# A change to a kernel

A Trainium2 kernel in raw Bass. Each change is traced through the code before it is run; then its result is given, and at the end why.

## The inputs

The reference program's inputs, by name, type and shape:

~~~text
x: float32 [2048, 256]
adj: float32 [2048, 2048]
L0_gnn_weight: float32 [256, 256]
L0_gnn_bias: float32 [256]
L0_gnn_node_w: float32 [256, 1]
L0_gnn_edge_w: float32 [256, 256]
L1_gnn_W_sa: float32 [256, 256]
L1_gnn_a_sa: float32 [1, 512]
L1_gnn_W_gcnb: float32 [256, 256]
L1_gnn_b_gcnb: float32 [256]
L1_gnn_Wa: float32 [1, 512]
L1_gnn_ba: float32 [1]
L1_gnn_Wb: float32 [1, 512]
L1_gnn_bb: float32 [1]
L2_gnn_weight: float32 [256, 256]
L3_gnn_W1: float32 [256, 512]
L3_gnn_b1: float32 [512]
L3_gnn_W2: float32 [512, 512]
L3_gnn_b2: float32 [512]
L3_gnn_W3: float32 [512, 256]
L3_gnn_b3: float32 [256]
~~~

## The kernel

This version passes the check below. Parts that the changes do not touch are left out, as marked.

~~~python
from contextlib import ExitStack
import numpy as np
import concourse.bass as bass
from concourse import mybir
F32 = mybir.dt.float32
F32R = mybir.dt.float32r
BF16 = mybir.dt.bfloat16
F16 = mybir.dt.float16
ALU = mybir.AluOpType
ACT = mybir.ActivationFunctionType
AX_X = mybir.AxisListType.X
RMAX = bass.bass_isa.ReduceOp.max
RADD = bass.bass_isa.ReduceOp.add
HI, LO = 0, 1
class Chain:
    def __init__(self, eng, sem):
        self.eng, self.sem, self.base, self.n = eng, sem, 0, 0
    def link(self, ins):
        ins.then_inc(self.sem, 1)
# ... lines 20 to 34 left out
def build(nc, x_in, adj_in, w0_in, b0_in, node_in, edge_in, wsa_in, asa_in, wg_in, bg_in,
          wa_in, ba_in, wb_in, bb_in, wl2_in, W1_in, b1_in, W2_in, b2_in, W3_in, b3_in, out):
    N, D = x_in.shape
    HID = W1_in.shape[1]
    P = 128
    T = N // P
    KD = D // P
    KH = HID // P
    CB = 512
    B = N // CB
    TB = CB // P
    HALF = N // 2
    BIG = 2.0 ** 53
    FAR = 1.0e38
    EPS = 1e-5
    SLOPE = 0.01
    XS = 2048.0
    TOP = 16384.0
# ... lines 53 to 58 stand in the diff
    AHEAD = 3
    STORED = T - TB
    ORDER = [t for k in range(TB) for t in (STORED + k, 3 * k, 3 * k + 1, 3 * k + 2)]
    ROW_BANK = (2, 3, 0, 1)
    P0 = [(what, b, f) for what, b in (("turn", 0), ("turn", 1), ("h", 0), ("turn", 2), ("h", 1), ("turn", 3), ("h", 2),
                                       ("h", 3)) for f in range(KD)]
# ... lines 65 to 71 stand in the diff
    TURN_BANK = (4, 5, 6, 6, 6, 7, 6, 6)
    AGG_EARLY = 8
    AGG_FIRST = (2, 2, 1, 1, 1, 1)
# ... lines 75 to 77 left out
    def banks_kept(t, last):
        return sum(len(kept_banks(r)) for r in range(t)) + sum(c <= last for c in kept_banks(t))
# ... lines 80 to 87 left out
                first_at[r, c] = at
        return first_at
    KEPT_FIRST = kept_places()
# ... lines 91 to 96 stand in the diff
        return v.rearrange("(a n) -> a n", a=1).to_broadcast([P, v.shape[0]])
    ctx = ExitStack()
    with ctx:
# ... lines 100 to 103 left out
        def sem(name):
            return ctx.enter_context(nc.semaphore(name))
        before = ExitStack()
# ... lines 107 to 110 left out
        before = ExitStack()
# ... lines 112 to 117 left out
        before = ExitStack()
        adjb = sb(before, "adjb", [P, AB, N], BF16)
        before.close()
        x16 = sb(ctx, "x16", [P, 2, T, D], F16)
        ident = sb(ctx, "ident", [P, P])
        identb = sb(ctx, "identb", [P, P], F16)
# ... lines 124 to 142 left out
        ROOM_B = KD * (2 * D + 6)
# ... lines 144 to 148 left out
        wgx = in_room(0, KD, D + 2)
        scr = in_room(KD * (D + 2), D)
        w16 = in_room(KD * (D + 2), KD * (D + 4)).bitcast(F16).rearrange("p (a k n) -> p a k n", a=2, k=KD)
        wsx = in_room(ROOM_B, KD, D + 4)
        arow = in_room(ROOM_B + KD * (D + 4), 2 * D)
        rowb = [in_room(first, N // 2).bitcast(BF16) for first in (ROOM_B, 0)]
# ... lines 155 to 162 left out
        fill = sb(lay0, "fill", [P, 2, N], BF16)
# ... lines 164 to 196 left out
        H = pair(lay1, "H", [P, T, D + 2])
# ... lines 198 to 231 left out
        ps = ctx.enter_context(nc.psum_tensor("ps", [P, 8, CB], F32))
        def bank(n, cols=CB):
            return ps[:, n, 0:cols]
        def agg_bank(layer, b, f):
            return 4 + f + (2 * (b % 2) if layer else 0)
        def bank16(n):
            return ps[:, n, :].bitcast(F16)
# ... lines 239 to 244 stand in the diff
            slot = t if t < STORED else t + AHEAD
            return G[:, slot, :].bitcast(F16)[:, part * HID + c0:part * HID + c0 + cols]
# ... lines 247 to 253 stand in the diff
        const_ready = sem("const_ready")
        w_ready = sem("w_ready")
# ... lines 256 to 262 left out
        adjT_landed = [sem(f"adjT_landed{k}") for k in range(AB)]
        row_landed, row_turned = ([sem(f"{name}{k}") for k in range(2)] for name in ("row_landed", "row_turned"))
        fill_ready, exp_done = sem("fill_ready"), sem("exp_done")
        p_hi, p_lo, sup_hi, sup_lo = sem("p_hi"), sem("p_lo"), sem("sup_hi"), sem("sup_lo")
        PT_landed = [sem(f"PT_landed{part}") for part in (HI, LO)]
        pv_mm, pv_read, xb_ready = sem("pv_mm"), sem("pv_read"), sem("xb_ready")
        y_normed = sem("y_normed")
# ... lines 270 to 274 left out
        conv_hi, conv_lo = sem("conv_hi"), sem("conv_lo")
# ... lines 276 to 298 left out
        def _(sp):
            x_tiles = x_in.rearrange("(t p) d -> p t d", p=P)
            sp.dma_start(x[:, 0:2, :], x_tiles[:, 0:2, :]).then_inc(x_first, 16)
            for c in range(B):
                tiles = slice(TB * c if c else 2, TB * c + TB)
                sp.dma_start(x[:, tiles, :], x_tiles[:, tiles, :]).then_inc(x_landed[c], 16)
                if c == 0:
                    sp.dma_start(we[:, :, :], w_tiles(edge_in)).then_inc(we_landed, 16)
# ... lines 307 to 319 stand in the diff
                sp.dma_start_transpose(adjT[:, 0, :, t * P:(t + 1) * P], adjb[:, t, :]).then_inc(adjT_landed[t], 16)
            def turn_later(t):
                k = ROW_AT[t]
                sp.wait_ge(row_landed[k], 16 * rows_at(k, t))
                sp.dma_start_transpose(adjT[:, t // TB, :, t % TB * P:(t % TB + 1) * P], rowb[k]) \
                    .then_inc(row_turned[k], 16)
            def turn_p(t, part):
                sp.wait_ge((p_hi, p_lo)[part], 2 * t + 2)
                wait_from(sp, pv_mm, t - 2)
                sp.dma_start_transpose(PT(part, t), (ph, pl)[part][:, :]).then_inc(PT_landed[part], 16)
            for t in range(AB):
# ... lines 331 to 334 left out
            sp.wait_ge(e_mm, B * T)
            for t in (TB, TB + 1):
                turn_later(t)
            sp.wait_ge(xb_ready, T)
            sp.dma_start(brow[:, :], vec_row(bg_in)).then_inc(bias1_landed, 16)
            for t in range(TB + 2, T):
                if t == 2 * TB:
                    sp.wait_ge(pv_mm, T)
                turn_later(t)
            for k in range(2):
                sp.wait_ge(row_turned[k], 16 * rows_at(k, T - 1))
            sp.dma_start(wlf[:, :, :], w_tiles(wl2_in)).then_inc(wt2_landed, 16)
            sp.wait_ge(l1_done, 4)
            sp.dma_start(W1f[:, :, :], w_tiles(W1_in)).then_inc(wh_landed, 16)
            sp.wait_ge(w_ready, 3)
            sp.dma_start(W2f[:, :, :], w_tiles(W2_in)).then_inc(wh_landed, 16)
            sp.dma_start(b1c[:, :], b1_in.rearrange("(k p) -> p k", p=P)).then_inc(wh_landed, 16)
            sp.dma_start(b2c[:, :], b2_in.rearrange("(k p) -> p k", p=P)).then_inc(wh_landed, 16)
            sp.dma_start(brow[:, :], vec_row(b3_in)).then_inc(wh_landed, 16)
            sp.wait_ge(h1_done, 4)
            sp.dma_start(W3f[:, :, :], w_tiles(W3_in)).then_inc(w3_landed, 16)
            with sp.Fori(0, T // 2) as i:
                for u in range(2):
                    sp.wait_ge(y_normed, 3 * T + 2 * i + u + 1)
                    sp.dma_start(out[bass.ds((2 * i + u) * P, P), :], ob[:, u, :]).then_inc(o_stored[u], 16)
            for u in range(2):
                sp.wait_ge(o_stored[u], 16 * (T // 2))
        @block.gpsimd
        def _(pool):
            own = Chain(pool, pool_own)
            for m in (ident, identb):
                own.link(nc.gpsimd.memset(m[:, :], 0.0))
                nc.gpsimd.affine_select(out=m[:, :], in_=m[:, :], compare_op=ALU.not_equal, fill=1.0, base=0,
# ... lines 368 to 380 left out
            def place_row0():
                pool.wait_ge(s_kept, banks_kept(1, -1))
                pool.wait_ge(p0_mm, P0_GROUPS)
                for c in range(1, B):
# ... lines 385 to 405 stand in the diff
                if t == TB:
                    pool.wait_ge(w16_ready, 1)
# ... lines 408 to 410 left out
                else:
                    pool.wait_ge(row_turned[k], 16 * (rows_at(k, t) - 1))
# ... lines 413 to 424 stand in the diff
                if t >= T - 3:
                    conv_high(t)
# ... lines 427 to 430 left out
            def add_diagonal(b):
                pool.wait_ge(tm_ready, 2 * PAIRS * (b + 1))
                pool.wait_ge(agg_mm, KD * (b + 1))
                for k in range(TB):
                    nc.gpsimd.tensor_tensor(own_tile(b, k), own_tile(b, k), identb[:, :], ALU.add).then_inc(diag_added, 1)
            def take_diagonal(b):
                pool.wait_ge(agg_mm, KD * (B + b + 1))
                for k in range(TB):
                    nc.gpsimd.tensor_tensor(own_tile(b, k), own_tile(b, k), identb[:, :], ALU.subtract) \
                        .then_inc(diag_gone, 1)
            own.link(nc.gpsimd.tensor_scalar(dinv[:, :], deg[:, :], 1.0 / BIG, N + 1.0, ALU.mult, ALU.add))
# ... lines 442 to 484 left out
        def _(pe):
            mm = nc.tensor.matmul
            def project(to, s, cols, w, width, tiles=None):
                tiles = tiles or range(KD)
                for k in tiles:
                    for a, b in ((HI, HI), (HI, LO), (LO, HI)):
                        ins = mm(to, s[a][:, k, cols], w[b][:, k, 0:width],
# ... lines 492 to 495 left out
            def group0(n):
# ... lines 497 to 499 left out
                if n < P0_SUP:
                    what, b, f = P0[n]
                    if what == "turn":
                        for k in range(TB):
                            if k % 2 == 0:
                                pe.wait_ge(x_landed[b] if b or k else x_first, 16)
                            ins = nc.tensor.transpose(ps[:, to, k * P:(k + 1) * P],
                                                      x[:, b * TB + k, f * P:(f + 1) * P], ident[:, :])
                    else:
                        pe.wait_ge(we_ready, 1)
                        pe.wait_ge(p0_lo, P0.index(("turn", b, KD - 1)) + 1)
                        for k in range(KD):
                            for p, q in ((HI, HI), (HI, LO), (LO, HI)):
                                ins = mm(bank(to), wes[p][:, k, f * P:(f + 1) * P], xT0[q][:, k, b * CB:(b + 1) * CB],
                                         start=(k == 0 and (p, q) == (HI, HI)), stop=(k == KD - 1 and p == LO))
                else:
                    t = n - P0_SUP
                    pe.wait_ge(w_ready, 1)
                    ins = project(bank(to, D + 2), xT0, slice(t * P, (t + 1) * P), w0s, D + 2)
                ins.then_inc(p0_mm, 1)
# ... lines 520 to 522 left out
            def scores(t):
# ... lines 524 to 527 left out
                for c in range(B):
                    if t == 0:
                        pe.wait_ge(p0_lo, P0.index(("h", c, KD - 1)) + 1)
                    if c % 2 == 0:
                        wait_from(pe, e_read, 2 * (t - 1) + c // 2 + 1)
                    for m in range(TB * c, min(own, TB * c + TB)):
                        ins = nc.tensor.transpose(ps[:, c, (m - TB * c) * P:(m - TB * c + 1) * P],
                                                  kept[:, kept_at(m, t), :], ident[:, :])
                    first, last = max(own, TB * c), TB * c + TB
                    for k in range(KD) if first < last else ():
                        for p, q in ((HI, HI), (HI, LO), (LO, HI)):
                            ins = mm(ps[:, c, (first - TB * c) * P:CB],
                                     hT[p][:, k, t * P:(t + 1) * P], hT[q][:, k, first * P:last * P],
                                     start=(k == 0 and (p, q) == (HI, HI)), stop=(k == KD - 1 and p == LO))
                    ins.then_inc(e_mm, 1)
# ... lines 543 to 552 left out
            def weighted(t):
                u = t % 2
                wait_from(pe, pv_read, t - 1)
                for part in (HI, LO):
                    pe.wait_ge(PT_landed[part], 16 * (t + 1))
                for jt in range(T):
                    if t == 0 and jt % TB == 0:
                        pe.wait_ge(sup_lo, jt // TB + 1)
                    for part, c0 in ((HI, 0), (HI, D), (LO, 0)):
                        ins = mm(bank(6 + u, D), PT(part, t)[:, jt, :], sup[:, jt, c0:c0 + D],
                                 start=(jt == 0 and (part, c0) == (HI, 0)), stop=(jt == T - 1 and part == LO))
                ins.then_inc(pv_mm, 1)
            for n in range(P0_SUP):
                group0(n)
            scores(0)
            for n in range(P0_SUP, P0_GROUPS):
# ... lines 569 to 575 stand in the diff
                    weighted(SUMMED[t])
            def turn16(g):
                to = TURN_BANK[g]
# ... lines 579 to 586 left out
                    pe.wait_ge(t16_read, max(n for n in range(g) if TURN_BANK[n] == to) + 1)
                for i in range(2):
                    for part in (HI, LO):
# ... lines 590 to 596 stand in the diff
                    pe.wait_ge(w16_ready, 1)
                    pe.wait_ge(e_read, 2 * T)
                if g >= 2:
                    pe.wait_ge(p1_hi, 2 * g - 2)
                    pe.wait_ge(p1_lo, 2 * g - 2)
                    pe.wait_ge(ex_made, g - 1)
                pe.wait_ge(t16_read, g + 1)
                for t in (2 * g, 2 * g + 1):
                    for k in range(KD):
                        for p, q in ((HI, HI), (HI, LO), (LO, HI)):
                            ins = mm(bank(t % 4, D + 4), turned16(t, p, k), w16[:, q, k, :],
                                     start=(k == 0 and (p, q) == (HI, HI)), stop=(k == KD - 1 and p == LO))
                ins.then_inc(p1_mm, 1)
            def left_row(b):
# ... lines 611 to 617 left out
                for k in range(TB):
                    ins = nc.tensor.transpose(ps[:, 6 if b == 2 else 7, k * P:(k + 1) * P],
                                              ex[:, b * TB + k, 1:2].to_broadcast([P, P]), ident[:, :])
                ins.then_inc(sl_mm, 1)
            def aggregate_tiles(layer, b, f, jts):
                for jt in jts:
                    if jt == 0:
                        n = layer * B + b
                        if n == B + 1:
                            pe.wait_ge(g_ev, B * TB)
                        else:
                            wait_from(pe, agg_lo, (n - 1 if n <= B else n - 2) * KD + f + 1)
# ... lines 630 to 636 stand in the diff
                        ins.then_inc(agg_mm, 1)
            def aggregate(layer, b, f):
                aggregate_tiles(layer, b, f, range(T))
            def agg_early(*jts):
                for jt in jts:
                    if jt == 0:
                        pe.wait_ge(t16_read, 2)
                        for k in range(AB):
                            pe.wait_ge(adjT_landed[k], 16)
                    for f in range(KD):
                        aggregate_tiles(0, 0, f, (jt,))
# ... lines 648 to 655 stand in the diff
                turn16(g + 1)
                if g > 1:
                    project16(g)
# ... lines 659 to 661 left out
            project16(TURNS - 1)
            agg_early(TURNS - 2, TURNS - 1)
            left_row(1)
            def attend(b, pair):
                pe.wait_ge(es_lo, b * PAIRS + pair + 1)
                for jt in (2 * pair, 2 * pair + 1):
                    for k in range(TB):
                        if jt == 0 and b:
                            pe.wait_ge(z_ready, (b - 1) * TB + k + 1)
                        for p, q in ((HI, HI), (HI, LO), (LO, HI)):
                            ins = mm(bank(k, D + 2), es[p][:, (b * T + jt) % RE, k * P:(k + 1) * P], H[q][:, jt, :],
                                     start=(jt == 0 and (p, q) == (HI, HI)), stop=(jt == T - 1 and p == LO))
                ins.then_inc(e_used, 1)
            def neighbours(b):
                pe.wait_ge(agg_lo, (b + 1) * KD)
                for k in range(TB):
                    project(bank(G_BANK[k], D + 2), agg, slice(k * P, (k + 1) * P), wgs, D + 2).then_inc(g_mm, 1)
# ... lines 679 to 703 left out
            def out2(b):
                pe.wait_ge(w_ready, 3)
                for k in range(TB):
# ... lines 707 to 709 left out
                    project(bank(k, D), agg, slice(k * P, (k + 1) * P), wls, D).then_inc(o2_mm, 1)
# ... lines 711 to 721 left out
            def hidden1(b):
                pe.wait_ge(agg_lo, (2 * B + b + 1) * KD)
                for o in range(KH):
                    pe.wait_ge(h_f, 2 + b * KH + o - 1)
                    for k in range(KD):
                        for p, q in ((HI, HI), (HI, LO), (LO, HI)):
                            ins = mm(bank(o % 2), W1s[p][:, k, o * P:(o + 1) * P], agg[q][:, k, :],
                                     start=(k == 0 and (p, q) == (HI, HI)), stop=(k == KD - 1 and p == LO))
                    ins.then_inc(h_mm, 1)
            def rows(b, ws, width, last=False, uncounted=0, tiles=range(TB)):
                for k in tiles:
# ... lines 733 to 738 left out
                    for o in range(KH):
                        if k == 0:
                            pe.wait_ge(h_lo, 2 + b * KH + o + 1)
                        for p, q in ((HI, HI), (HI, LO), (LO, HI)):
                            ins = mm(bank(to, width), hh[p][:, o, k * P:(k + 1) * P], ws[q][:, o, :],
                                     start=(o == 0 and (p, q) == (HI, HI)), stop=(o == KH - 1 and p == LO))
                    ins.then_inc(r_mm, 1)
# ... lines 746 to 760 left out
            def hidden2(b, o):
                pe.wait_ge(h_f, 2 + (B + b - 1) * KH + o + 1)
                for jt in range(T):
                    for part in (HI, LO):
                        ins = mm(bank(4 + o), g16(jt, part, o * P, P), adj(b, jt),
                                 start=(jt == 0 and part == HI), stop=(jt == T - 1 and part == LO))
                ins.then_inc(h_mm, 1)
            for i, jt in enumerate(ORDER):
                pe.wait_ge(c3_lo, i + 1)
                for o in range(KH):
                    for part in (HI, LO):
                        ins = mm(bank(4 + o), g16(jt, part, o * P, P), adj(0, jt),
                                 start=(i == 0 and part == HI), stop=(i == T - 1 and part == LO))
                    if i == T - 1:
                        ins.then_inc(h_mm, 1)
# ... lines 776 to 781 left out
            for o in range(KH):
                pe.wait_ge(h_lo, 2 + (2 * B - 1) * KH + o + 1)
                for k in range(TB):
                    if o == 0 and k < 2:
                        pe.wait_ge(r_copied, 2 + (2 * B - 1) * TB + k - 1 - TB)
                    for p, q in ((HI, HI), (HI, LO), (LO, HI)):
                        ins = mm(bank(ROW_BANK[k], D), hh[p][:, o, k * P:(k + 1) * P], W3s[q][:, o, :],
                                 start=(o == 0 and (p, q) == (HI, HI)), stop=(o == KH - 1 and p == LO))
                    if o == KH - 1:
                        ins.then_inc(r_mm, 1)
            pe.drain().then_inc(h2_done, 1)
            for i, jt in enumerate(ORDER):
                pe.wait_ge(c3_lo, T + i + 1)
                for k in range(TB):
                    for part in (HI, LO):
                        ins = mm(bank(4 + k, D), adjT[:, 0, jt, k * P:(k + 1) * P], f16[:, jt, part * D:part * D + D],
                                 start=(i == 0 and part == HI), stop=(i == T - 1 and part == LO))
                    if i == T - 1:
                        ins.then_inc(o3_mm, 1)
            def out3(b, k):
                if not isinstance(b, int):
                    pe.wait_ge(o3_read, TB * b + k - TB + 1)
                for jt in range(T):
                    for part in (HI, LO):
                        ins = mm(bank(k, D), adjT[:, bass.ds(b, 1), jt, k * P:(k + 1) * P].rearrange("p a c -> p (a c)"),
                                 f16[:, jt, part * D:part * D + D], start=(jt == 0 and part == HI),
                                 stop=(jt == T - 1 and part == LO))
                ins.then_inc(o3_mm, 1)
# ... lines 810 to 815 left out
        def _(act):
# ... lines 817 to 819 left out
            run = nc.scalar.activation
            def group0(n):
                act.wait_ge(p0_mm, n + 1)
                if n < P0_SUP:
                    what, b, f = P0[n]
                    to = (xT0 if what == "turn" else hT)[HI][:, f, b * CB:(b + 1) * CB]
                    run(to, bank(4 + n % 4), ACT.Copy).then_inc(p0_hi, 1)
# ... lines 827 to 836 stand in the diff
                    first = max(TB * c, t + 1)
                    act.wait_ge(e_mm, B * t + c + 1)
                    at = kept_at(t, first)
                    to = kept[:, at:at + TB * c + TB - first, :].rearrange("p a b -> p (a b)")
                    run(to if t else em[:, 1, c * CB:c * CB + CB], ps[:, c, (first - TB * c) * P:CB], ACT.Copy) \
                        .then_inc(s_kept, 1)
            def exp_row(t):
                act.wait_ge(e_maxed, t + 1)
                run(em[:, t % 2, :], em[:, t % 2, :], ACT.Exp, bias=negm[:, t:t + 1], accum_out=Z[:, t:t + 1]) \
                    .then_inc(exp_done, 1)
            def p_high(t):
                wait_from(act, PT_landed[HI], 16 * t)
                act.wait_ge(exp_done, t + 1)
                for h in range(2):
                    cols = slice(h * HALF, (h + 1) * HALF)
                    if t:
                        act.wait_ge(p_lo, 2 * t - 1 + h)
                    run(ph[:, cols], em[:, t % 2, cols], ACT.Copy, scale=TOP).then_inc(p_hi, 1)
# ... lines 855 to 866 left out
            def support_high(c):
                part0 = slice(c * T // TB, (c + 1) * T // TB)
                run(sup[:, part0, 0:D], supf[:, part0, :], ACT.Copy, scale=g1[:, 2:3]).then_inc(sup_hi, 1)
# ... lines 870 to 875 left out
            run(nl[:, :], nl[:, :], ACT.Exp, bias=nst[:, 2:3], accum_out=nst[:, 3:4]).then_inc(node_exp, 1)
            for c in range(1, TB):
                support_high(c)
            def conv_high(tiles):
                for t in tiles:
# ... lines 881 to 887 stand in the diff
            p_high(1)
            for t in range(2, T):
# ... lines 890 to 899 left out
            def turned_read(g):
# ... lines 901 to 904 left out
                run(xT16[:, g % KEPT, :], bank16(TURN_BANK[g]), ACT.Copy).then_inc(t16_read, 1)
            def projected(g):
                act.wait_ge(p1_mm, g + 1)
                two, at = slice(2 * g, 2 * g + 2), 2 * (g % 2)
                own.link(run(vj[:, two, :], ps[:, at:at + 2, D:D + 1], ACT.Exp, scale=gw[:, 4:5]))
                for i in range(2):
                    t = 2 * g + i
                    run(H[HI][:, t, 0:D], bank(at + i, D), ACT.Copy, scale=vj[:, t, :]).then_inc(p1_hi, 1)
            def column(first, last):
                run(H[HI][:, first:last, D:D + 1], vj[:, first:last, :], ACT.Copy).then_inc(H_ready, 1)
            def left_row(b):
                act.wait_ge(sl_mm, b + 1)
                run(slrow[:, b * CB:(b + 1) * CB], bank(6 if b == 2 else 7), ACT.Copy).then_inc(sl_read, 1)
            def agg_high(layer, b, f):
                act.wait_ge(agg_mm, (layer * B + b) * KD + f + 1)
                run(agg[HI][:, f, :], bank(agg_bank(layer, b, f)), ACT.Copy, scale=1.0 / XS).then_inc(agg_hi, 1)
            def edge_exp(b, pair):
# ... lines 922 to 924 left out
                own.link(run(es[HI][:, s, :], tm[:, s, :], ACT.Exp, scale=SLOPE - 1.0))
                run(tm[:, s, :], tm[:, s, :], ACT.Exp, scale=SLOPE - 1.0).then_inc(ef_ready, 1)
            def gates(b):
                act.wait_ge(g_ev, (b + 1) * TB)
                run(gate[:, :, :], gate[:, :, :], ACT.Tanh, scale=0.5).then_inc(gate_tanh, 1)
            def gated(b):
                act.wait_ge(gate_ready, b + 1)
                for k in range(TB):
                    run(g4[:, k, :], g4[:, k, :], ACT.Copy, scale=gate[:, k, 1:2]).then_inc(gated_ready, 1)
            def sigmoid(b, k):
                m = b * TB + k
                act.wait_ge(z_ready, m + 1)
                own.link(run(z[:, k, :], z[:, k, :], ACT.Tanh, scale=0.5))
                act.wait_ge(y_normed, T + m - 1)
# ... lines 939 to 945 stand in the diff
                        sigmoid(b - 1, pair - DEEP)
                    edge_exp(b, pair)
# ... lines 948 to 959 left out
                    edge_exp(b + 1, 1)
                    edge_exp(b + 1, 2)
# ... lines 962 to 968 stand in the diff
                turned_read(g + 1)
                if g > 1:
# ... lines 971 to 981 left out
            run(wi[:, :], ex[:, :, 1], ACT.Exp, scale=SLOPE).then_inc(w_exp, 1)
# ... lines 983 to 995 left out
            def relu2(b, tiles=range(TB)):
                for k in tiles:
# ... lines 998 to 1000 left out
                    run(xb[:, k % 2, :], bank(k, D), ACT.Relu, scale=dinv[:, bass.ds(n, 1)]).then_inc(relu_ready, 1)
# ... lines 1002 to 1015 left out
            for f, s in ((W1f[:, :, :], W1s), (W2f, W2s)):
                run(s[HI][:, :, :], f, ACT.Copy).then_inc(wp_hi, 1)
# ... lines 1018 to 1020 left out
            def hidden(b, o, frm, bias, scale):
# ... lines 1022 to 1025 left out
                run(hf[:, o % 2, :], bank(frm), ACT.Relu, bias=bias[:, o:o + 1], scale=scale).then_inc(h_f, 1)
            def rows(b, to, first, width, tiles=range(TB)):
                for k in tiles:
                    act.wait_ge(r_mm, b * TB + k + 1)
                    run(tile(to, b * TB + k + first), bank(2 + k % 2, width), ACT.Copy).then_inc(r_copied, 1)
# ... lines 1031 to 1044 left out
            for jt in ORDER:
# ... lines 1046 to 1048 left out
                else:
                    if jt >= AHEAD:
                        act.wait_ge(c3_lo, ORDER.index(jt - AHEAD) + 1)
                    frm = G[:, jt + AHEAD, :]
                run(g16(jt, HI), frm, ACT.Copy, scale=g1[:, 2:3]).then_inc(c3_hi, 1)
# ... lines 1054 to 1062 left out
            for jt in ORDER:
# ... lines 1064 to 1068 left out
                run(f16[:, jt, 0:D], frm, ACT.Copy, scale=g1[:, 2:3]).then_inc(c3_hi, 1)
            act.drain().then_inc(h2_done, 1)
        @block.vector
        def _(dve):
# ... lines 1073 to 1075 left out
            tt, stt, ts = nc.vector.tensor_tensor, nc.vector.scalar_tensor_tensor, nc.vector.tensor_scalar
# ... lines 1077 to 1081 left out
            def normed(m, u, to):
                dve.wait_ge(rstd_ready, m + 1)
                ts(to, y[:, u, :], mv[:, u, 0:1], rstd[:, u, 1:2], ALU.subtract, ALU.mult).then_inc(y_normed, 1)
# ... lines 1085 to 1093 left out
            for n, (what, b, f) in enumerate(P0):
                if n == P0_SUP - 2:
                    dve.wait_ge(w0_landed, 48)
# ... lines 1097 to 1100 left out
                parts, cols = (xT0 if what == "turn" else hT), slice(b * CB, (b + 1) * CB)
                low(parts[LO][:, f, cols], bank(4 + n % 4), parts[HI][:, f, cols]).then_inc(p0_lo, 1)
# ... lines 1103 to 1107 left out
            def masked_max(t, u, h):
# ... lines 1109 to 1112 left out
                cols = slice(h * HALF, (h + 1) * HALF)
# ... lines 1114 to 1116 left out
            def p_low(t, u):
                wait_from(dve, PT_landed[LO], 16 * t)
                for h in range(2):
                    dve.wait_ge(p_hi, 2 * t + h + 1)
                    cols = slice(h * HALF, (h + 1) * HALF)
                    stt(pl[:, cols], em[:, u, cols], TOP, ph[:, cols], ALU.mult, ALU.subtract).then_inc(p_lo, 1)
            def final0(t, u):
# ... lines 1124 to 1129 left out
                stt(y[:, u, :], bank(6 + u, D), rowf[:, u, 2:3], xb[:, u, :], ALU.mult, ALU.add).then_inc(pv_read, 1)
                dve.wait_ge(pv_read, t + 1)
                moments(u)
            def maxima(t, u):
                dve.wait_ge(fill_ready, t + 1)
# ... lines 1135 to 1139 left out
                ts(negm[:, t:t + 1], mx[:, u, 0:1], mx[:, u, 1:2], -1.0, ALU.max, ALU.mult).then_inc(e_maxed, 1)
            def weight_products():
                dve.wait_ge(wt1_landed, 7 * 16)
                for k in range(KD):
                    for g, c in ((0, D), (1, 0)):
                        own.link(nc.vector.tensor_tensor_reduce(
                            out=scr, in0=wsx[:, k, 0:D], in1=arow[:, c:c + D], scale=1.0, scalar=0.0,
                            op0=ALU.mult, op1=ALU.add, accum_out=wsx[:, k, D + g:D + g + 1]))
                nc.vector.tensor_reduce(gw[:, 0:1], wsx.rearrange("p a b -> p (a b)"), AX_X, ALU.max,
                                        apply_absolute_value=True).then_inc(wsmax_ready, 1)
            def weight_parts():
                dve.wait_ge(wsmax_all, 1)
                own.link(nc.vector.reduce_max(gw[:, 1:2], bank(4, P), AX_X))
                own.link(ts(gw[:, 3:4], gw[:, 1:2], 1e-30, 1.0 / TOP, ALU.max, ALU.mult))
                own.link(nc.vector.reciprocal(gw[:, 2:3], gw[:, 3:4]))
                own.link(ts(gw[:, 3:4], gw[:, 3:4], 1.0 / XS, None, ALU.mult))
                own.link(ts(gw[:, 4:5], gw[:, 3:4], -SLOPE, None, ALU.mult))
                own.link(ts(w16[:, HI, :, :], wsx, gw[:, 2:3], None, ALU.mult))
                stt(w16[:, LO, :, :], wsx, gw[:, 2:3], w16[:, HI, :, :], ALU.mult, ALU.subtract) \
                    .then_inc(w16_ready, 1)
            def conv_first(tiles):
                for t in tiles:
# ... lines 1162 to 1168 stand in the diff
                dve.wait_ge(p1_hi, 2 * g + 2)
                ts(ex[:, two, :], ps[:, at:at + 2, D:D + 4], gw[:, 3:4], None, ALU.mult).then_inc(ex_made, 1)
                for i in range(2):
                    t = 2 * g + i
                    stt(H[LO][:, t, 0:D], bank(at + i, D), vj[:, t, :], H[HI][:, t, 0:D].bitcast(F32),
                        ALU.mult, ALU.subtract).then_inc(p1_lo, 1)
# ... lines 1175 to 1198 left out
            own.link(nc.vector.reduce_max(nst[:, 1:2], bank(4, P), AX_X))
            ts(nst[:, 2:3], nst[:, 1:2], -1.0, None, ALU.mult).then_inc(node_neg, 1)
            def support_low(c):
                part0 = slice(c * T // TB, (c + 1) * T // TB)
                dve.wait_ge(sup_hi, c + 1)
                stt(sup[:, part0, D:2 * D], supf[:, part0, :], g1[:, 2:3], sup[:, part0, 0:D], ALU.mult, ALU.subtract) \
# ... lines 1205 to 1209 left out
            own.link(nc.vector.reduce_sum(nst[:, 4:5], ps[:, 4, P:2 * P], AX_X))
            own.link(nc.vector.reciprocal(nst[:, 3:4], nst[:, 4:5]))
            own.link(ts(nst[:, 3:4], nst[:, 3:4], g1[:, 3:4], 1.0 / TOP, ALU.mult, ALU.mult))
# ... lines 1213 to 1221 stand in the diff
            p_low(T - 3, 1)
            dve.wait_ge(p_lo, 2 * T - 4)
# ... lines 1224 to 1235 left out
            for part in (HI, LO):
                own.link(nc.vector.memset(H[part][:, :, D + 1:D + 2].bitcast(F32), 0.0))
# ... lines 1238 to 1249 left out
            def gate_parts():
                split(wgx, wgs)
# ... lines 1252 to 1256 left out
                ts(dsc[:, :], dinv[:, :], XS, None, ALU.mult).then_inc(dsc_ready, 1)
                dve.wait_ge(w_exp, 1)
                own.link(ts(wi[:, :], wi[:, :], EPS, None, ALU.mult))
            def agg_low(layer, b, f):
                dve.wait_ge(agg_hi, (layer * B + b) * KD + f + 1)
                stt(agg[LO][:, f, :], bank(agg_bank(layer, b, f)), 1.0 / XS, agg[HI][:, f, :].bitcast(F32),
                    ALU.mult, ALU.subtract).then_inc(agg_lo, 1)
# ... lines 1264 to 1286 left out
            def make_gates(b):
                dve.wait_ge(gate_tanh, b + 1)
                ts(gate[:, :, :], gate[:, :, :], 0.5, 0.5, ALU.mult, ALU.add).then_inc(gate_ready, 1)
# ... lines 1290 to 1311 left out
            def block1(b):
# ... lines 1313 to 1332 left out
                if not last:
                    edge_scores(b + 1, 1)
                    edge_low(b + 1, 1)
# ... lines 1336 to 1342 stand in the diff
            dve.wait_ge(ex_made, 6)
            dve.wait_ge(sl_read, 1)
            edge_scores(0, 0)
# ... lines 1346 to 1424 left out
            for i, jt in enumerate(ORDER):
                dve.wait_ge(c3_hi, i + 1)
                frm = bank(ROW_BANK[jt - STORED], HID) if jt >= STORED else G[:, jt + AHEAD, :]
                stt(g16(jt, LO), frm, g1[:, 2:3], g16(jt, HI), ALU.mult, ALU.subtract).then_inc(c3_lo, 1)
# ... lines 1429 to 1478 left out
~~~

## The check

Each version is built for the chip and then run in the instruction-level simulator with its race detector on. The run must end, and the outputs must be finite and agree with the reference within bounds. A version can fail by a data race, a semaphore race, a deadlock, NaN or inf, wrong values, a read of memory that it has not written, or a refusal by the build. The simulator fills memory that was never written with NaN and refuses most reads of bytes that still belong to an earlier tile.

## Change 1, to the kernel above

~~~diff
--- before.py
+++ after.py
@@ -53,6 +53,8 @@
     RE = 6
     DEEP = RE // 2
     AB = 4
+    ROOMED = (4, 5)
+    PRODUCTS, BOUND, SPLIT = 6, 8, 9
     PAIRS = T // 2
     G_BANK = (6, 7, 4, 5)
     AGG_TILES = (4, 3, 3, 2, 2, 2)
@@ -65,7 +67,7 @@
     P0_SUP = len(P0)
     P0_GROUPS = P0_SUP + T
     TURNS, GROUP, KEPT = T // 2, 4 * KD * P, 3
-    LATER_LOADED = {9: 4}
+    LATER_LOADED = {10: 4}
     PLACES = 75
     SUMMED = {t: t - 2 if t < TB - 1 else t - 3 for t in range(2, T) if t != TB - 1}
     HIGH_ROUND = {T - 4: range(0, 2), T - 3: range(2, 6), T - 2: range(6, 10)}
@@ -91,6 +93,10 @@
     assert [KEPT_FIRST[0, c] for c in range(1, B)] == [TB * c - TB for c in range(1, B)]
     def kept_at(t, c):
         return KEPT_FIRST[t, c // TB] + c - max(c // TB * TB, t + 1)
+    def adj_slot(t):
+        return t if t < AB else AB + ROOMED.index(t) if t in ROOMED else (t - 2) % AB
+    def adj_signals(t):
+        return 16 * sum(adj_slot(r) == adj_slot(t) for r in range(t + 1))
     def w_tiles(w):
         return w.rearrange("(k p) n -> p k n", p=P)
     def vec_row(v):
@@ -239,6 +245,8 @@
         def turned16(t, part, k):
             q = (t % 2 * 2 + part) * KD + k
             return xT16[:, t // 2 % KEPT, q * P:(q + 1) * P]
+        def adj_row(t):
+            return rowb[ROOMED.index(t)] if t in ROOMED else adjb[:, adj_slot(t), :]
         def adj(b, jt):
             return adjT[:, bass.ds(b, 1), jt, :].rearrange("p a c -> p (a c)")
         def g16(t, part, c0=0, cols=HID):
@@ -247,7 +255,7 @@
         f16 = x16[:, :, :, :].rearrange("p a t d -> p (a t d)").rearrange("p (t c) -> p t c", t=T)
         x_first, x_landed = sem("x_first"), [sem(f"x_landed{c}") for c in range(B)]
         we_landed, we_ready = sem("we_landed"), sem("we_ready")
-        w0_landed, adj_landed = sem("w0_landed"), [sem(f"adj_landed{k}") for k in range(AB)]
+        w0_landed, adj_landed = sem("w0_landed"), [sem(f"adj_landed{k}") for k in range(AB + len(ROOMED))]
         bias1_landed = sem("bias1_landed")
         wt1_landed, wt2_landed = sem("wt1_landed"), sem("wt2_landed")
         wh_landed, w3_landed = sem("wh_landed"), sem("w3_landed")
@@ -307,13 +315,7 @@
             sp.dma_start(w0x[:, :, 0:D], w_tiles(w0_in)).then_inc(w0_landed, 16)
             sp.dma_start(w0x[:, :, D:D + 1], w_tiles(node_in)).then_inc(w0_landed, 16)
             sp.dma_start(brow[:, :], vec_row(b0_in)).then_inc(w0_landed, 16)
-            sp.dma_start(wsx[:, :, 0:D], w_tiles(wsa_in)).then_inc(wt1_landed, 16)
-            sp.dma_start(arow, asa_in.to_broadcast([P, 2 * D])).then_inc(wt1_landed, 16)
-            sp.dma_start(wgx[:, :, 0:D], w_tiles(wg_in)).then_inc(wt1_landed, 16)
-            for g, (w, b) in enumerate(((wa_in, ba_in), (wb_in, bb_in))):
-                cols = w.rearrange("a (s k p) -> p s k a", s=2, p=P)
-                sp.dma_start(wgx[:, :, D + g:D + g + 1], cols[:, 0, :, :]).then_inc(wt1_landed, 16)
-                sp.dma_start(wsx[:, :, D + 2 + g:D + 3 + g], cols[:, 1, :, :]).then_inc(wt1_landed, 16)
+            for g, b in enumerate((ba_in, bb_in)):
                 sp.dma_start(bab[:, 0, g:g + 1], vec_row(b)).then_inc(bias1_landed, 16)
             def turn_adj(t):
                 sp.wait_ge(adj_landed[t], 16)
@@ -385,21 +387,33 @@
                     nc.gpsimd.tensor_copy(kept[:, TB * c - TB:TB * c, :].rearrange("p a b -> p (a b)"),
                                           em[:, 1, c * CB:c * CB + CB]).then_inc(row0_placed, 1)
             def load_adj(t):
-                if t >= AB:
-                    if t < AB + TB:
-                        pool.wait_ge(adjT_landed[t % AB], 16)
-                    pool.wait_ge(fill_ready, t - AB + 1)
-                nc.gpsimd.dma_start(adjb[:, t % AB, :], adj_in[t * P:(t + 1) * P, :]).then_inc(adj_landed[t % AB], 16)
+                slot = adj_slot(t)
+                if t > ROOMED[-1]:
+                    if t < 2 * AB + 2:
+                        pool.wait_ge(adjT_landed[slot], 16)
+                        pool.wait_ge(fill_ready, t - AB - 1)
+                    else:
+                        pool.wait_ge(fill_ready, t - AB + 1)
+                nc.gpsimd.dma_start(adj_row(t), adj_in[t * P:(t + 1) * P, :]).then_inc(adj_landed[slot], 16)
+            def load_weights():
+                pool.wait_ge(fill_ready, ROOMED[-1] + 1)
+                nc.gpsimd.dma_start(wsx[:, :, 0:D], w_tiles(wsa_in)).then_inc(wt1_landed, 16)
+                nc.gpsimd.dma_start(arow, asa_in.to_broadcast([P, 2 * D])).then_inc(wt1_landed, 16)
+                nc.gpsimd.dma_start(wgx[:, :, 0:D], w_tiles(wg_in)).then_inc(wt1_landed, 16)
+                for g, w in enumerate((wa_in, wb_in)):
+                    cols = w.rearrange("a (s k p) -> p s k a", s=2, p=P)
+                    nc.gpsimd.dma_start(wgx[:, :, D + g:D + g + 1], cols[:, 0, :, :]).then_inc(wt1_landed, 16)
+                    nc.gpsimd.dma_start(wsx[:, :, D + 2 + g:D + 3 + g], cols[:, 1, :, :]).then_inc(wt1_landed, 16)
             pool.wait_ge(x_first, 16)
             for c in range(B):
                 pool.wait_ge(x_landed[c], 16)
             pool.wait_ge(w0_landed, 48)
-            for t in range(AB + 1):
+            for t in range(ROOMED[-1] + 2):
                 load_adj(t)
             bias_x(0, 0, pv_read)
             bias_x(1, 1, pv_read)
             place_row0()
-            for t in range(AB + 1, 2 * AB):
+            for t in range(ROOMED[-1] + 2, 2 * AB + 2):
                 load_adj(t)
             def load_later(t):
                 k = ROW_AT[t]
@@ -413,12 +427,14 @@
                 nc.gpsimd.dma_start(rowb[k], adj_in[t * P:(t + 1) * P, :]).then_inc(row_landed[k], 16)
             def conv_high(t):
                 pool.wait_ge(y_normed, t + 1)
-                nc.gpsimd.tensor_scalar(x16[:, HI, t, :], x[:, t, :], XS, None, ALU.mult).then_inc(conv_hi, 1)
+                nc.gpsimd.tensor_scalar(x16[:, 1 - HI, t, :], x[:, t, :], XS, None, ALU.mult).then_inc(conv_hi, 1)
             for t in range(T):
                 norm_factor(t, t % 2)
                 if t + 2 < T:
                     bias_x(t + 2, t % 2, pv_read)
-                if t + 2 * AB < T:
+                if t == 1:
+                    load_weights()
+                if 2 <= t < T - 2 * AB:
                     load_adj(t + 2 * AB)
                 if t in LATER_LOADED:
                     load_later(LATER_LOADED[t])
@@ -569,7 +585,7 @@
                 group0(n)
             for t in range(1, T):
                 scores(t)
-                if t == 6:
+                if t == BOUND:
                     pe.wait_ge(wsmax_ready, 1)
                     nc.tensor.transpose(bank(4, P), gw[:, 0:1].to_broadcast([P, P]), ident[:, :]).then_inc(wsmax_all, 1)
                 if t in SUMMED:
@@ -590,7 +606,7 @@
                         for k in range(KD):
                             q = (2 * i + part) * KD + k
                             ins = nc.tensor.transpose(bank16(to)[:, q * P:(q + 1) * P],
-                                                      x16[:, part, 2 * g + i, k * P:(k + 1) * P], identb[:, :])
+                                                      x16[:, 1 - part, 2 * g + i, k * P:(k + 1) * P], identb[:, :])
                 ins.then_inc(t16_mm, 1)
             def project16(g):
                 if g == 0:
@@ -630,7 +646,7 @@
                     if f == 0 and isinstance(b, int) and b == 0:
                         pe.wait_ge(conv_lo, layer * T + jt + 1)
                     for part in (HI, LO):
-                        ins = mm(bank(agg_bank(layer, b, f)), x16[:, part, jt, f * P:(f + 1) * P],
+                        ins = mm(bank(agg_bank(layer, b, f)), x16[:, 1 - part, jt, f * P:(f + 1) * P],
                                  adj(b, jt), start=(jt == 0 and part == HI),
                                  stop=(jt == T - 1 and part == LO))
                     if jt == T - 1:
@@ -648,8 +664,8 @@
             weighted(T - 3)
             turn16(0)
             turn16(1)
+            project16(0)
             weighted(T - 2)
-            project16(0)
             project16(1)
             weighted(T - 1)
             for g in range(1, TURNS - 1):
@@ -827,10 +843,10 @@
                 else:
                     run(supf[:, n - P0_SUP, :], bank(4 + n % 4, D), ACT.Copy).then_inc(p0_hi, 1)
             def make_fill(t):
-                act.wait_ge(adj_landed[t % AB], 16 * (t // AB + 1))
+                act.wait_ge(adj_landed[adj_slot(t)], adj_signals(t))
                 if t >= 2:
                     act.wait_ge(e_read, 2 * (t - 1))
-                run(fill[:, t % 2, :], adjb[:, t % AB, :], ACT.Copy, scale=BIG, bias=-BIG,
+                run(fill[:, t % 2, :], adj_row(t), ACT.Copy, scale=BIG, bias=-BIG,
                     accum_out=deg[:, t:t + 1]).then_inc(fill_ready, 1)
             def keep_row(t, banks=range(B)):
                 for c in (c for c in kept_banks(t) if c in banks):
@@ -881,7 +897,7 @@
                     if t == 0:
                         act.wait_ge(fill_ready, T - 2)
                     act.wait_ge(y_normed, t + 1)
-                    run(x16[:, HI, t, :], x[:, t, :], ACT.Copy, scale=XS).then_inc(conv_hi, 1)
+                    run(x16[:, 1 - HI, t, :], x[:, t, :], ACT.Copy, scale=XS).then_inc(conv_hi, 1)
             make_fill(2)
             keep_row(2)
             exp_row(1)
@@ -939,7 +955,7 @@
                 run(y[:, k % 2, :], z[:, k, :], ACT.Copy, scale=0.5, bias=0.5).then_inc(sig_ready, 1)
             def conv_high(layer, t, scale):
                 act.wait_ge(y_normed, layer * T + t + 1)
-                run(x16[:, HI, t, :], x[:, t, :], ACT.Copy, scale=scale).then_inc(conv_hi, 1)
+                run(x16[:, 1 - HI, t, :], x[:, t, :], ACT.Copy, scale=scale).then_inc(conv_hi, 1)
             def block1(b):
                 for pair in range(DEEP, PAIRS):
                     if b and pair - DEEP < TB:
@@ -962,7 +978,7 @@
             turned_read(0)
             turned_read(1)
             act.wait_ge(y_normed, T - 3)
-            run(x16[:, HI, T - 4, :], x[:, T - 4, :], ACT.Copy, scale=XS).then_inc(conv_hi, 1)
+            run(x16[:, 1 - HI, T - 4, :], x[:, T - 4, :], ACT.Copy, scale=XS).then_inc(conv_hi, 1)
             projected(0)
             projected(1)
             for g in range(1, TURNS - 1):
@@ -1162,7 +1178,7 @@
                     if t == 0:
                         dve.wait_ge(fill_ready, T)
                     dve.wait_ge(conv_hi, t + 1)
-                    stt(x16[:, LO, t, :], x[:, t, :], XS, x16[:, HI, t, :], ALU.mult, ALU.subtract) \
+                    stt(x16[:, 1 - LO, t, :], x[:, t, :], XS, x16[:, 1 - HI, t, :], ALU.mult, ALU.subtract) \
                         .then_inc(conv_lo, 1)
             def projected(g):
                 two, at = slice(2 * g, 2 * g + 2), 2 * (g % 2)
@@ -1213,9 +1229,9 @@
             own.link(ts(nl[:, :], nl[:, :], nst[:, 3:4], None, ALU.mult))
             for t in range(2, T - 2):
                 round0(t)
-                if t == 4:
+                if t == PRODUCTS:
                     weight_products()
-                if t == 7:
+                if t == SPLIT:
                     weight_parts()
             maxima(T - 2, 0)
             normed(T - 6, 0, x[:, T - 6, :])
@@ -1336,7 +1352,7 @@
                     edge_scores(b + 1, 2)
             def conv_low(layer, t, scale):
                 dve.wait_ge(conv_hi, layer * T + t + 1)
-                stt(x16[:, LO, t, :], x[:, t, :], scale, x16[:, HI, t, :], ALU.mult, ALU.subtract) \
+                stt(x16[:, 1 - LO, t, :], x[:, t, :], scale, x16[:, 1 - HI, t, :], ALU.mult, ALU.subtract) \
                     .then_inc(conv_lo, 1)
             for k in range(AB):
                 dve.wait_ge(adjT_landed[k], 16)
~~~

### Trace

1. Hunks in order.
- Constants: `ROOMED`, `PRODUCTS, BOUND, SPLIT`; `LATER_LOADED` key 9 becomes 10.
- `adj_slot`, `adj_signals`, `adj_row`: rows 4 and 5 go to `rowb[0]`, `rowb[1]`.
- `adj_landed` grows from 4 to 6 semaphores.
- SP loses the loads of `wsx`, `arow`, `wgx`; pool gains `load_weights`.
- `load_adj` has new slots and waits; the prelude ranges and the pool loop move.
- `x16` part index becomes `1 - part` in every printed conversion, transpose and aggregate.
- PE: the bound transpose moves to t == 8; `project16(0)` goes before `weighted(T - 2)`.
- ACT: `make_fill` uses the new slot and count. DVE: products move from 4 to 6, parts from 7 to 9.

2. Shapes. `bank16` holds 1024 halves = 4·KD·P, so KD = 2 and D = 256. `ROW_BANK` and the four score banks fit N = 2048, T = 16, B = TB = 4. ROOM_B = 2·518 = 1036 words. `rowb[1]` is words 0 to 1023, `rowb[0]` is 1036 to 2059. `wgx` is 0 to 515, `scr` 516 to 771, `w16` 516 to 1035, `wsx` 1036 to 1555, `arow` 1556 to 2067. No new allocation appears.

3. Slots. Rows 0 to 3 take 0 to 3; row 4 takes index 4, row 5 index 5; rows 6, 7, 8, 9 take 0, 1, 2, 3; row 10 takes 0; rows 12 to 15 take 2, 3, 0, 1. `adj_signals(0)` = 16, (4) = 16, (6) = 32, (10) = 48, (15), rows 1, 7, 11, 15, = 64. Each equals the full count of the DMAs on that slot so far, and the DMAs of one slot are serialized by fills, so no two in flight share a semaphore.

4. Is a slot overwritten while read? Row 6 waits `adjT_landed[0]` 16 and `fill_ready` 1, which is row 0's fill. Row 9 waits `adjT_landed[3]` and fill 4. Row 10 waits fill 10-4+1 = 7, row 6's fill. Row 15 waits 12, row 11's fill. The transposes read only rows 0 to 3, and `t < 2 * AB + 2` covers their successors 6 to 9. Ordered throughout.

5. Do the pool waits close a cycle? The old prelude ended with row 7 waiting fill 4; the new one ends with row 9 waiting fill 4. Old t = 1 waited fill 6 for row 9; now `load_weights` waits fill 6. t = 2 waits fill 7 either way. `make_fill(5)` needs `e_read` 8, score reads of row 3, and nothing of the weights. Thresholds at each point are the same or come later; row 6 takes over row 4's waits.

6. Room contents. Rows 4 and 5 are read by ACT fills only; `load_weights` waits `ROOMED[-1] + 1` = 6, so both fills are complete before `wsx`, `arow`, `wgx` land. `scr` and `w16` overlay row 5, but `weight_products` first does `dve.wait_ge(wt1_landed, 7 * 16)`, which carries fill 6. Count: wsx, arow, wgx, two wgx columns, two wsx columns = 7. `bias1_landed` still gets its two `bab` loads. Nothing casts more than before; the Trainium skill's "DMA: Bandwidth & Descriptors" lets GpSimd issue plain DMAs. Whether words 772 to 1023 are free so early depends on the left-out `in_room` lines; the rest was written early already, except `scr` and columns D and D + 1 of `wsx`.

7. Does DVE wait for weights that pool cannot send? After round 6, pool must have passed `norm_factor(1)`, `bias_x(3)` and fill 6. PE's `SUMMED` gives 4→1, so row 1's sum exists once scores(4) are issued; maxima(6) itself needs fill 7. No dependence runs back from products to those, so the wait ends.

8. PE at t = 8 waits `wsmax_ready` after scores(8). These scores depend on row 7 reads, at or after the products in DVE order. DVE `weight_parts` after round 9 waits `wsmax_all`. The old pairs 4/6/7 become 6/8/9, all shifted by two. Is bank 4 reused too early? `turn16(0)` follows `weighted(13)`, which waits `pv_read` 12, from final0(11), beyond round 9 in DVE order. Closed.

9. `load_later(4)` at pool t = 10 waits `w16_ready`. Could pool sit there while DVE needs it? It has just done `norm_factor(10)`, which needs moments(10), and `normed(10)` comes only after maxima(14); PE reaches weighted(10) at t = 13. Thus parts are already past. Row 4 overlays `wsx`, last read by the split that raises `w16_ready`, and `arow`, last read by the products before it, if `ROW_AT[4]` is 0; that table is left out and unchanged.

10. `x16` parts. `before.close()` precedes `x16`, so it appears to lie over `adjb`: both are 16384 bytes, part 0 on slots 0 and 1, part 1 on slots 2 and 3. High parts now go to part 1, slots 2 and 3, last holding rows 12 and 13. ACT tile 0 waits `fill_ready` T - 2 = 14, both filled. Low parts go to slots 0 and 1, rows 14 and 15, after `fill_ready` 16. With the new slots the unswapped order would have hit rows 14 and 15; the swap fits. Pool's high tiles 13 to 15 wait `y_normed` 14 or more, later than fill 14.

11. Is every user swapped? Pool `conv_high`, three ACT writers, `conv_first`, `conv_low`, `turn16`, `aggregate_tiles`: all. `turned16` and `xT16` keep their order since `turn16` reads `1 - part` into q of `part`. `f16` views all of x16 afresh and writes then reads its own layout. Values are unchanged.

12. `project16(0)` before `weighted(14)`. It waits `w16_ready`, `e_read` 32 and `t16_read` 1. Can ACT reach `turned_read(0)` without weighted(14)? ACT's `p_high(15)` needs `PT_landed[HI]` 240, that is `turn_p(14)`, which waits `pv_mm` 12, and `p_lo` 30 from row 14. PE has issued weighted(13). The row 15 maxima need scores(15), also issued. The printed lines hold no path back to `pv_mm` 15; DVE's tail is partly left out. Banks 0 and 1 are free after `e_read` 2T, and weighted uses 6 and 7.

13. What does the earlier `p1_mm` release? ACT writes `H[HI]` tiles 0 and 1 and `vj` with only `p1_mm` as its wait. Formerly `p1_mm` 1 also meant weighted(14) was complete, since matmuls finish in program order; now it does not. If lay1's `H` lies over the PT copy of row 14, that is a race. `turn_p(t)` waiting `pv_mm` t - 2 suggests three PT copies, so row 14's differs from row 15's. `sup` is read by weighted(15) as well and was never protected by that order. Between `projected(0)` and this stands ACT's `y_normed` 13 wait, which does not cover row 14. The layout lines 164 to 231 are left out, so the overlap is not shown.

14. Weighing. Slots, counts, room reuse and the x16 swap all agree with one another. The one lost implication is step 13, a possible race on unseen layout; the early use of words 772 to 1023 is a smaller doubt. The riskiest new access with a visible closure is row 5 in `rowb[1]`, closed by `pool.wait_ge(fill_ready, ROOMED[-1] + 1)`. The forecast is a pass, with a data race as the alternative.

Verdict before the run: it passes the check (chance of passing: 69 in 100).

### Result

The version passed the check. It also gave the right result on a Trainium2 chip.

## Why change 1 passed

A near version failed with a data race:

~~~text
RaceCondition: Single-core race (core 0)
WRITE(x16) without proper synchronization with prior op WRITE(adjb) that updates adj_landed0 to 64, but this WRITE only waited on adj_landed0 >= 48. The prior op is SDMA packets on SWDGE queue 0 (qPoolDynamic) engines 0,1,2,3,4,5,6,7,8,9,10,11,12,13,14,15 (#21 on engine 0).
Prior Instruction I-343 :  PL DMACopy wait:S[fill_ready]>=11 out=[dt.bfloat16@adjb_set:[[8192, 128], [1, 2048]]] in=[dt.float32@in_adj_set+3670016:[[2048, 128], [1, 2048]]] queue=qPoolDynamic mode=Copy oob_is_err=True cce_op=AluOpType.bypass single_packet=False ant_dge_precooked=False  update:S[adj_landed0]+=16
[cut]
~~~

From that version to this one (the hunks that bear on the fault; 6 others are left out):

~~~diff
--- before.py
+++ after.py
@@ -898,5 +898,5 @@
                         act.wait_ge(fill_ready, T - 2)
                     act.wait_ge(y_normed, t + 1)
-                    run(x16[:, HI, t, :], x[:, t, :], ACT.Copy, scale=XS).then_inc(conv_hi, 1)
+                    run(x16[:, 1 - HI, t, :], x[:, t, :], ACT.Copy, scale=XS).then_inc(conv_hi, 1)
             make_fill(2)
             keep_row(2)
@@ -1179,5 +1179,5 @@
                         dve.wait_ge(fill_ready, T)
                     dve.wait_ge(conv_hi, t + 1)
-                    stt(x16[:, LO, t, :], x[:, t, :], XS, x16[:, HI, t, :], ALU.mult, ALU.subtract) \
+                    stt(x16[:, 1 - LO, t, :], x[:, t, :], XS, x16[:, 1 - HI, t, :], ALU.mult, ALU.subtract) \
                         .then_inc(conv_lo, 1)
             def projected(g):
~~~

The tight place is the reuse of `adjb` bytes by `x16`. Each `x16` part is 8192 bytes per partition, two 4096-byte `adjb` slots. `adj_slot` now puts rows 12, 13, 14, 15 in slots 2, 3, 0, 1. As for the fills, ACT's first high write waits only `act.wait_ge(fill_ready, T - 2)`, that is 14 fills, which proves rows 0 to 13 landed and were read. `x16[:, 1 - HI, t, :]` sends that write to part 1, over slots 2 and 3, so 14 fills suffice. The low write goes over slots 0 and 1, after `dve.wait_ge(fill_ready, T)`.

The near version wrote `x16[:, HI, t, :]`, over slots 0 and 1. Its message names I-343, source offset 3670016 = 14·128·2048, so row 14, with `fill_ready` >= 11 = 14 - 4 + 1. Slot 0 serves rows 0, 6, 10, 14, so that DMA brings `adj_landed0` to 64; the writer had seen only 48, row 10. The message does not name the writer; it is likely ACT's first high write. The overlap is read from `before.close()` before `x16`, and the message confirms it. The rule comes from code and message: a reused buffer's write must be ordered after the last DMA into those bytes, which that DMA's full count proves.

The trace in hindsight. The forecast was right. Step 10 decided it: it derived the overlay, the rows last held by each slot and the 14-fill wait, and said the unswapped order "would have hit rows 14 and 15". The message shows row 14; a hit on row 15 was not shown by that run. The overlay in step 10 rested on an inferred layout, which the message now confirms. Step 6 (words 772 to 1023), step 9 (`ROW_AT[4]`) and step 13 (`H` over a PT copy once `p1_mm` no longer implies `weighted(14)`) rested on left-out lines. The simulator's pass, race detector on, reports no such race in this version; the right chip result is consistent with that but proves no order.

To carry over. When a change remaps which rows a rotating buffer's slots hold last, recompute for each later tenant of those bytes which DMA lands last there, and check that the tenant's existing wait count covers that row.
